# A change to a kernel

A Trainium2 kernel in raw Bass. Each change is traced through the code before it is run; then its result is given, and at the end why.

## The inputs

The reference program's inputs, by name, type and shape:

~~~text
x: float32 [128, 32, 256]
cond_2048: float32 [128, 256]
L0_cond_W_ih: float32 [256, 768]
L0_cond_W_hh: float32 [256, 768]
L0_cond_b_ih: float32 [768]
L0_cond_b_hh: float32 [768]
L1_cond_ada_w: float32 [256, 1536]
L1_cond_ada_b: float32 [1536]
L1_cond_qkv_w: float32 [256, 6144]
L1_cond_qkv_b: float32 [6144]
L1_cond_out_w: float32 [2048, 256]
L1_cond_out_b: float32 [256]
L1_cond_ffn_w1: float32 [256, 1024]
L1_cond_ffn_b1: float32 [1024]
L1_cond_ffn_w2: float32 [1024, 256]
L1_cond_ffn_b2: float32 [256]
L2_cond_W_emb: float32 [256, 512]
L2_cond_b_emb: float32 [512]
L2_cond_g_norm: float32 [256]
L2_cond_W_qkv: float32 [256, 768]
L2_cond_g_q: float32 [16]
L2_cond_g_k: float32 [16]
L2_cond_W_out: float32 [256, 256]
L3_cond_coupling: float32 [256, 256]
L3_cond_bias: float32 [256]
~~~

## The kernel

This version passes the check below. Parts that the changes do not touch are left out, as marked.

~~~python
from contextlib import ExitStack
import concourse.bass as bass
from concourse import mybir
# ... lines 4 to 9 stand in the diff
C = D // P
LOT_B = 16
LOTS = B // LOT_B
LOT = LOT_B * T
G = LOT // P
GB = P // T
H = 16
DH1 = 128
DH2 = D // H
INNER = H * DH1
QUAD = 4
QUADS = H // QUAD
# ... lines 22 to 27 stand in the diff
for _name, _n in (("b_ih", 6), ("b_hh", 6), ("ada_b", 12), ("qkv_b", 48), ("out_b", 2), ("ffn_b1", 8),
                  ("ffn_b2", 2), ("b_emb", 4), ("g_norm", 2), ("bias", 2), ("g_q", 1), ("g_k", 1)):
    ROWS[_name] = (sum(n for _, n in ROWS.values()), _n)
N_ROWS = sum(n for _, n in ROWS.values())
SHIFT1, SCALE1, GATE1, SHIFT2, SCALE2, GATE2, SCALE3, SHIFT3 = range(0, 16, 2)
class Signal:
    def __init__(self, sem, per=0):
        self.sem, self.per = sem, per
    def at(self, turn, k):
        return turn * self.per + k
class Chain:
    def __init__(self, eng, sem):
        self.eng, self.sem, self.base, self.k = eng, sem, 0, 0
# ... lines 41 to 46 left out
def first_fills():
    def qk(q):
        return [(n, QUAD * q + h, "act") for h in range(QUAD) for n in ("q", "k")]
# ... lines 50 to 70 left out
class Ring:
    def __init__(self, fills, banks, filled, emptied, lead=0):
        self.fills, self.banks, self.filled_sem, self.emptied_sem = fills, banks, filled, emptied
# ... lines 74 to 86 left out
    def filled(self, turn, name, i):
        return turn * len(self.fills) + (self.ordinal[(name, i)] + self.lead)
    def emptied(self, turn, name, i):
        return turn * self.per[self.who[(name, i)]] + (self.nth[(name, i)] + self.ahead[self.who[(name, i)]])
    def wait_filled(self, eng, turn, name, i):
        eng.wait_ge(self.filled_sem, self.filled(turn, name, i))
        return self.bank(name, i)
    def wait_emptied(self, eng, turn, name, i):
        eng.wait_ge(self.emptied_sem[self.who[(name, i)]], self.emptied(turn, name, i))
    def wait_free(self, eng, turn, name, i):
        k = self.ordinal[(name, i)] - 1
        same = [j for j in range(len(self.fills)) if (j - k) % len(self.banks) == 0 and j < k]
        if same:
            self.wait_emptied(eng, turn, *self.fills[same[-1]][:2])
        else:
            mine = self.bank(name, i)
            before = [f[:2] for f in self.fills if self.bank(*f[:2]) is mine]
            self.wait_emptied(eng, turn - 1, *before[-1])
        return self.bank(name, i)
CHAIN1, CHAIN2 = 20, 23
def build(nc, A, out):
    with ExitStack() as ctx:
        def sb(name, shape, dt=F32):
            return ctx.enter_context(nc.sbuf_tensor(name, shape, dt))
        def sem(name, per=0):
            return Signal(ctx.enter_context(nc.semaphore(name)), per)
# ... lines 113 to 142 stand in the diff
        h_buf = view("h_buf", 0, 512).rearrange("p (s c b) -> p s c b", s=2, c=C)
        gate_r = view("gate_r", 512, 256).rearrange("p (c b) -> p c b", c=C)
        gate_z = view("gate_z", 768, 256).rearrange("p (c b) -> p c b", c=C)
        one_z = view("one_z", 1024, 256).rearrange("p (c b) -> p c b", c=C)
# ... lines 147 to 154 stand in the diff
        v_tok = view("v_tok", 6144, 2048).rearrange("p (g n) -> p g n", g=G)
        yT = view("yT", 6144, 1024).rearrange("p (c n) -> p c n", c=C)
        x_tok = view("x_tok", 7168, 1024).rearrange("p (g d) -> p g d", g=G)
        prob = view("prob", 8192, 512)
        probT = view("probT", 8704, 2048).rearrange("p (h n) -> p h n", h=H)
        oT = view("oT", 10752, 2048).rearrange("p (h n) -> p h n", h=QUAD)
        x_lot = view("x_lot", 10752, 1024).rearrange("p (c n) -> p c n", c=C)
# ... lines 162 to 174 stand in the diff
        q_of = [view(f"q{i}", 256 * i, 256).rearrange("p (c b) -> p c b", c=C) for i in range(4)]
        p_of = [view(f"p{i}", 1024 + 256 * i, 256).rearrange("p (c b) -> p c b", c=C) for i in range(4)]
        names = ("drive", "tanh", "sq", "v", "base", "q_rise", "q_rise3", "q_twice3", "q_part3", "q_raw",
                 "p_fall", "p_rest", "p_rise", "p_rise3", "p_twice3", "p_part3", "p_raw", "outT")
        net = {n: view(n, 2048 + 256 * k, 256).rearrange("p (c b) -> p c b", c=C) for k, n in enumerate(names)}
# ... lines 180 to 186 stand in the diff
        rstd = sb("rstd", [P, G])
        stats3, mean_var3, spread3, rstd3 = (sb(n, s) for n, s in (("stats3", [P, G, 6]), ("mean_var3", [P, G, 2]), ("spread3", [P, G]), ("rstd3", [P, G])))
        soft_max = sb("soft_max", [P, 2, 16])
        soft_sum = sb("soft_sum", [P, 2, 16])
        soft_inv = sb("soft_inv", [P, 2, 16])
        ss2 = sb("ss2", [P, G, 2 * H])
        rstd2 = sb("rstd2", [P, G, 2 * H])
# ... lines 194 to 196 left out
        lot_w_in, lot_w2_in = sem("lot_w_in"), sem("lot_w2_in")
        consts, ident_step = sem("consts"), sem("ident_step")
        set_filled, set_act, set_dve = sem("set_filled"), sem("set_act"), sem("set_dve")
        set_chain = sem("set_chain")
        gates_ready = sem("gates_ready", 3)
        r_ready, z_ready, n_ready = sem("r_ready", 2), sem("z_ready", 2), sem("n_ready", 2)
        r_used = sem("r_used", 2)
# ... lines 204 to 209 stand in the diff
        ring2 = Ring(fills2, bank[6:8], sem("filled2").sem, {w: sem(w + "_emptied2").sem for w in ("act", "dve")})
        spread_ready, rstd_ready, xn_ready, mod_ready = sem("spread_ready", 2), sem("rstd_ready", 2), sem("xn_ready", 2 * G), sem("mod_ready", 2 * C)
        spread3_ready, rstd3_ready, xn3_ready, mod3_ready = sem("spread3_ready", 1), sem("rstd3_ready", 1), sem("xn3_ready", G), sem("mod3_ready", C)
        exp_ready, probT_ready = sem("exp_ready", QUADS), sem("probT_ready", QUADS)
        exp2_ready, probT2_ready = sem("exp2_ready", G), sem("probT2_ready", G)
        oT_used, y_ready, yT_ready = sem("oT_used", QUADS - 1), sem("y_ready", 2), sem("yT_ready", 4)
# ... lines 216 to 229 left out
        def row(name):
            at, n = ROWS[name]
            return rows[at:at + n, :]
# ... lines 233 to 238 stand in the diff
        set_bank = {n: bank[i % 8] for i, n in enumerate(order)}
        set_who = {n: ("act" if n.startswith("x") and int(n[1:]) % 2 else "dve") for n in order}
        set_ord = {n: i + 1 for i, n in enumerate(order)}
# ... lines 242 to 245 left out
        SET_ACT, SET_DVE = (sum(set_who[n] == w for n in order) for w in ("act", "dve"))
        @block.sync
        def _(sp):
            sp.dma_start(cond, A["cond_2048"]).then_inc(cond_in.sem, 16)
# ... lines 250 to 252 left out
            for name, arg in names.items():
                sp.dma_start(row(name), A[arg].rearrange("(c p) -> c p", p=P)).then_inc(rows_in.sem, 16)
            for name, arg in (("g_q", "L2_cond_g_q"), ("g_k", "L2_cond_g_k")):
                src = A[arg].rearrange("(a o d) -> a o d", a=1, o=1).to_broadcast([1, HC, DH2])
                sp.dma_start(row(name).rearrange("a (h d) -> a h d", d=DH2), src).then_inc(rows_in.sem, 16)
            for i in range(4):
                sp.dma_start(x_rows[:, 8 * i:8 * i + 8, :], A["x"][:, 8 * i:8 * i + 8, :]).then_inc(x_in[i].sem, 16)
                if i == 0:
                    sp.dma_start(coup_rows, A["L3_cond_coupling"].rearrange("(c p) n -> p c n", p=P)).then_inc(coup_in.sem, 16)
            sp.dma_start(ada_w, A["L1_cond_ada_w"].rearrange("(c p) n -> p c n", p=P)).then_inc(ada_in.sem, 16)
            sp.dma_start(w_emb, A["L2_cond_W_emb"].rearrange("(c p) n -> p c n", p=P)).then_inc(emb_in.sem, 16)
            sp.dma_start(w_ih, A["L0_cond_W_ih"].rearrange("(c p) n -> p c n", p=P)).then_inc(gru_in.sem, 16)
# ... lines 265 to 274 stand in the diff
                sp.dma_start(out[:, bass.ds(t, 1), :].rearrange("b t d -> b (t d)"), out_rows).then_inc(out_sent.sem, 16)
                sp.wait_ge(out_sent.sem, out_sent.at(t, 16))
                sp.sem_inc(rows_free.sem, 1)
            sp.wait_ge(out_sent.sem, 16 * T)
        @block.gpsimd
        def _(pool):
            pool.memset(ident[:, :], 0.0).then_inc(ident_step.sem, 1)
            pool.memset(k_mask[:, :], 1.0).then_inc(ident_step.sem, 1)
            pool.memset(minus_half[:, :], -0.5).then_inc(ident_step.sem, 1)
            pool.wait_ge(ident_step.sem, 3)
            pool.affine_select(out=k_mask[:, :], in_=k_mask[:, :], compare_op=ALU.is_ge, fill=0.0,
                               base=0, pattern=[[-DH2, HC]], channel_multiplier=1).then_inc(ident_step.sem, 1)
            pool.wait_ge(ident_step.sem, 4)
            pool.affine_select(out=k_mask[:, :], in_=k_mask[:, :], compare_op=ALU.is_ge, fill=0.0,
                               base=DH2 - 1, pattern=[[DH2, HC]], channel_multiplier=-1).then_inc(consts.sem, 1)
# ... lines 290 to 302 stand in the diff
            def power(src, dst, dst_ready):
                n = src.shape[1]
                pool.tensor_tensor(dst, src, minus_half[:, 0:n], ALU.pow).then_inc(dst_ready.sem, 1)
# ... lines 306 to 308 left out
            def lot(s, r, ahead):
# ... lines 310 to 315 left out
                if s is not None:
                    pool.wait_ge(spread_ready.sem, spread_ready.at(s, 2))
                    power(spread[:, :], rstd[:, :], rstd_ready)
                    if r is not None:
                        pool.wait_ge(ring2.filled_sem, ring2.filled(r, "xo", 1))
                    pool.tensor_tensor(x2_tok, x0_tok, x_tok, ALU.add).then_inc(doubled.sem, 1)
# ... lines 322 to 325 left out
            with pool.Fori(1, LOTS - 1) as s:
# ... lines 327 to 329 left out
            def sum_out(t):
                pool.wait_ge(q_ready.sem, q_ready.at(t, 4 * C + C))
                xt = x_feat[:, :, bass.ds(t, 1), :].rearrange("p c t b -> p c (t b)")
                pool.tensor_tensor(net["outT"], xt, q_of[0], ALU.add).then_inc(outT_ready.sem, 1)
            def rest(t, i):
                pool.wait_ge(p_fall_ready.sem, p_fall_ready.at(t, i + 1))
                pool.tensor_tensor(net["p_rest"], net["p_fall"], p_of[0] if i < 3 else net["p_part3"], ALU.add).then_inc(p_rest_ready.sem, 1)
            def net_step(t, before):
# ... lines 338 to 341 left out
                pool.tensor_tensor(net["p_rise"], p_of[1], p_of[0], ALU.subtract).then_inc(p_rise_ready.sem, 1)
                pool.wait_ge(q_ready.sem, q_ready.at(t, C + C))
                pool.tensor_tensor(net["q_rise"], q_of[1], q_of[0], ALU.subtract).then_inc(q_rise_ready.sem, 1)
# ... lines 345 to 347 left out
                pool.tensor_tensor(net["p_part3"], net["p_rise3"], net["p_twice3"], ALU.add).then_inc(p_part3_ready.sem, 1)
# ... lines 349 to 352 left out
                pool.tensor_tensor(net["q_part3"], net["q_rise3"], net["q_twice3"], ALU.add).then_inc(q_part3_ready.sem, 1)
# ... lines 354 to 359 left out
        def set_fill(pe, name):
            at = order.index(name)
            if at >= 8:
                before = order[at - 8]
                pe.wait_ge({"act": set_act, "dve": set_dve}[set_who[before]].sem, set_emptied[before])
            return set_bank[name]
        @block.tensor
        def _(pe):
            mm = pe.matmul
# ... lines 369 to 400 left out
            pe.wait_ge(set_act.sem, SET_ACT)
            pe.wait_ge(set_dve.sem, SET_DVE)
            def gru_input(par, t):
                xt = lambda c: x_feat[:, c, bass.ds(t, 1), :].rearrange("p t b -> p (t b)") if not isinstance(t, int) else x_feat[:, c, t, :]
                for k, j0 in ((0, 0), (1, 2), (2, 4)):
                    for j in range(2):
                        for c in range(C):
                            last = mm(bank[4 * par + k][:, j * B:(j + 1) * B], w_ih[:, c, (j0 + j) * P:(j0 + j + 1) * P], xt(c),
                                      start=(j == 0 and c == 0), stop=(k == 2 and j == 1 and c == 1), skip_group_check=True)
                return last
            def gru_hidden(par, t):
                pe.wait_ge(h_ready.sem, h_ready.at(t, 2))
                for k, j0 in ((0, 0), (3, 4), (1, 2)):
                    for c in range(C):
                        for j in range(2):
                            last = mm(bank[4 * par + k][:, j * B:(j + 1) * B], w_hh[:, c, (j0 + j) * P:(j0 + j + 1) * P], h_buf[:, par, c, :],
# ... lines 417 to 419 left out
            with pe.Fori(0, T // 2 - 1) as i:
                gru_hidden(0, i * 2)
                gru_input(1, i * 2 + 1)
                gru_hidden(1, i * 2 + 1)
                gru_input(0, i * 2 + 2)
# ... lines 425 to 431 stand in the diff
                    return ring.bank(name, i)
                return ring.wait_free(pe, s, name, i)
            def to_tokens(ring, s, name, src):
                for j in range(2):
                    ps = begin(ring, s, name, j)
                    for gg in range(2):
                        for c in range(C):
                            last = pe.transpose(ps[:, gg * D + c * P:gg * D + (c + 1) * P], src[:, c, (2 * j + gg) * P:(2 * j + gg + 1) * P], ident[:, :])
                    last.then_inc(ring.filled_sem, 1)
            def to_features(ring, s, name, src):
                for c in range(C):
                    ps = begin(ring, s, name, c)
# ... lines 444 to 465 stand in the diff
                for g in range(G):
                    for h in range(QUAD):
                        for b in range(GB):
                            tok = slice(g * P + b * T, g * P + (b + 1) * T)
                            at_col = (g * QUAD + h) * T
                            last = mm(ps[b * T:(b + 1) * T, at_col:at_col + T], qT[:, h, tok], kT[:, h, tok], start=True, stop=True)
                last.then_inc(ring1.filled_sem, 1)
            def attend(s, q):
                pe.wait_ge(probT_ready.sem, probT_ready.at(s, q + 1))
                ring1.wait_emptied(pe, s, "v", G * q + G - 1)
                for h in range(QUAD):
                    ps = begin(ring1, s, "o", QUAD * q + h)
                    for g in range(G):
                        last = mm(ps[:, g * P:(g + 1) * P], v_tok[:, g, h * DH1:(h + 1) * DH1], probT[:, g * QUAD + h, :], start=True, stop=True)
                    last.then_inc(ring1.filled_sem, 1)
            def project_out(s, q):
                for h in range(QUAD):
                    ring1.wait_emptied(pe, s, "o", QUAD * q + h)
                    for c in range(C):
                        last = mm(y_bank[c][:, :], w_out[:, QUAD * q + h, c * P:(c + 1) * P], oT[:, h, :],
                                  start=(q == 0 and h == 0), stop=(q == QUADS - 1 and h == QUAD - 1))
                last.then_inc((oT_used if q < QUADS - 1 else y_ready).sem, 1)
            def mlp(s, ahead):
                for m in range(MLP // P):
                    project(s, "h", m, w_f1[:, :, m * P:(m + 1) * P])
                if ahead is not None:
                    lead_tokens(ahead)
                for m in range(MLP // P):
                    ring1.wait_emptied(pe, s, "h", m)
# ... lines 495 to 505 left out
            def project2(r):
                for g in range(G):
# ... lines 508 to 510 left out
                    last.then_inc(ring2.filled_sem, 1)
            def turn2(r, g):
# ... lines 513 to 516 left out
                last.then_inc(ring2.filled_sem, 1)
            def values2(r, g):
# ... lines 519 to 521 left out
                last.then_inc(ring2.filled_sem, 1)
            def scores2(r, g):
# ... lines 524 to 529 left out
                last.then_inc(ring2.filled_sem, 1)
            def attend2(r, g):
# ... lines 532 to 538 left out
                last.then_inc(ring2.filled_sem, 1)
            def project_out2(r, g):
# ... lines 541 to 544 left out
                last.then_inc(ring2.filled_sem, 1)
            def lot(s, r, ahead):
# ... lines 547 to 550 left out
                if s is not None:
                    pe.wait_ge(mod_ready.sem, mod_ready.at(s, C))
# ... lines 553 to 591 left out
                if s is not None:
                    pe.wait_ge(xn_ready.sem, xn_ready.at(s, 2 * G))
                    to_features(ring1, s, "m2", xn)
                    pe.wait_ge(mod_ready.sem, mod_ready.at(s, 2 * C))
# ... lines 596 to 602 left out
            lot(None, LOTS - 1, None)
            ring2.wait_emptied(pe, LOTS - 1, "xo", 1)
# ... lines 605 to 609 left out
            def net_step(t, before):
                for i in range(4):
# ... lines 612 to 614 left out
                    for j in range(C):
                        last = mm(pair[j][:, 0:B], ident[:, :], net["drive"][:, j, :], start=True, stop=False, skip_group_check=True)
# ... lines 617 to 619 left out
                    for j in range(C):
                        mm(pair[j][:, 0:B], minus_ident, p_of[i][:, j, :], start=False, stop=False, skip_group_check=True)
                    for k in range(C):
                        pe.wait_ge(tanh_ready.sem, tanh_ready.at(t, C * i + k + 1))
                        for j in range(C):
                            last = mm(pair[j][:, 0:B], coupT[:, k, j * P:(j + 1) * P], net["tanh"][:, k, :], start=False, stop=(k == C - 1), skip_group_check=True)
                            if k == C - 1:
                                last.then_inc(coupled.sem, 1)
# ... lines 628 to 633 stand in the diff
                net_step(2 * i + 2, 2 * i + 1)
            net_step(T - 1, T - 2)
            turn_out(T - 1)
        @block.scalar
        def _(act):
# ... lines 639 to 641 left out
            for i in range(1, X_PAIRS, 2):
                ps = filled_set(f"x{i}")
                act.activation(x_feat[:, :, 2 * i:2 * i + 2, :], ps[:, :].rearrange("p (c t b) -> p c t b", c=C, t=2), ACT.Copy).then_inc(set_act.sem, 1)
            act.wait_ge(set_dve.sem, SET_DVE)
            with act.Fori(0, T // 2) as i:
                for par in range(2):
                    t = i * 2 + par
                    act.wait_ge(gates_ready.sem, gates_ready.at(t, 1))
                    for c in range(C):
                        act.activation(gate_r[:, c, :], bank[4 * par][:, c * B:(c + 1) * B], ACT.Sigmoid, bias=bsum[:, c:c + 1]).then_inc(r_ready.sem, 1)
                    act.wait_ge(gates_ready.sem, gates_ready.at(t, 3))
                    for c in range(C):
                        act.activation(gate_z[:, c, :], bank[4 * par + 1][:, c * B:(c + 1) * B], ACT.Sigmoid, bias=bsum[:, 2 + c:3 + c]).then_inc(z_ready.sem, 1)
                    for c in range(C):
                        act.wait_ge(pre_ready.sem, pre_ready.at(t, c + 1))
                        act.activation(cand[:, c, :], pre_n[:, c, :], ACT.Tanh).then_inc(n_ready.sem, 1)
                        if c == 0:
                            act.wait_ge(z_ready.sem, z_ready.at(t, 2))
                            act.activation(one_z, gate_z, ACT.Copy, scale=-1.0, bias=1.0).then_inc(one_z_ready.sem, 1)
            act.wait_ge(x_added.sem, T + 2)
            act.wait_ge(zeroed.sem, 2)
            act.sem_inc(ring2.emptied_sem["act"], 2)
# ... lines 664 to 666 left out
            def stage(s):
                if not isinstance(s, int) or s > 0:
                    act.wait_ge(ring1.filled_sem, ring1.filled(s - 1, "m2", 1))
                    act.activation(tick[:, 3:4], minus_half[:, 0:1], ACT.Copy)
                for c in range(C):
                    act.activation(x_lot[:, c, :].rearrange("p (b t) -> p b t", t=T),
                                   x_feat[:, c, :, bass.ds(s * LOT_B, LOT_B)].rearrange("p t b -> p b t"), ACT.Copy).then_inc(staged.sem, 1)
            def lead(s):
                if not isinstance(s, int) or s > 0:
# ... lines 676 to 681 stand in the diff
                for h in range(QUAD * q, QUAD * q + QUAD):
                    for name, dst, k in (("q", qT, h), ("k", kT, H + h)):
                        empty(ring1, s, name, h, dst[:, h % QUAD, :], 512, ACT.Identity, bias=column("qkv_b", k))
# ... lines 685 to 687 left out
            def outputs(s, q):
                if q > 0:
                    act.wait_ge(oT_used.sem, oT_used.at(s, q))
                for h in range(QUAD * q, QUAD * q + QUAD):
                    empty(ring1, s, "o", h, oT[:, h % QUAD, :], 512, ACT.Identity, bias=column("qkv_b", 2 * H + h))
            def project2(r):
                for g in range(G):
                    empty(ring2, r, "qk", g, qk2[:, g, :], 512, ACT.Copy)
# ... lines 696 to 698 left out
                    act.activation(qk_sq, qk2[:, g, :], ACT.Square).then_inc(sq_ready.sem, 1)
            def values2(r, g):
                ps = ring2.wait_filled(act, r, "v", g)
                for c in range(C):
                    ins = act.activation(v_diag[c], ps[:, c * P:(c + 1) * P].rearrange("p (h d) -> p h d", d=DH2), ACT.Copy)
                ins.then_inc(ring2.emptied_sem["act"], 1)
            def lot(s, r, ahead):
# ... lines 706 to 709 left out
                for q in range(QUADS):
                    if s is not None:
                        exps(prob, (ring1.emptied_sem["dve"], ring1.emptied(s, "s", q)), exp_ready, DH1)
# ... lines 713 to 718 left out
                    if r is not None:
                        exps(prob2, (ring2.emptied_sem["dve"], ring2.emptied(r, "s", q)), exp2_ready, DH2)
# ... lines 721 to 741 left out
            ring2.wait_emptied(act, LOTS - 1, "xo", 1)
            def send_out(t):
                act.wait_ge(turned.sem, turned.at(t, 1))
                act.wait_ge(rows_free.sem, rows_free.at(t, 1))
                act.activation(out_rows, bank[4][:, 0:D], ACT.Copy).then_inc(out_ready.sem, 1)
# ... lines 747 to 754 left out
            def net_step(t, before, ahead):
                for i in range(4):
# ... lines 757 to 767 left out
                    if i == 1:
                        act.activation(net["p_twice3"], p_of[2], ACT.Copy, scale=2 / 3).then_inc(p_twice3_ready.sem, 1)
                        act.wait_ge(p_rise_ready.sem, p_rise_ready.at(t, 1))
                        act.activation(net["p_rise3"], net["p_rise"], ACT.Copy, scale=1 / 3).then_inc(p_rise3_ready.sem, 1)
                    if i == 2:
                        act.activation(net["q_twice3"], q_of[2], ACT.Copy, scale=2 / 3).then_inc(q_twice3_ready.sem, 1)
                        act.wait_ge(q_rise_ready.sem, q_rise_ready.at(t, 1))
                        act.activation(net["q_rise3"], net["q_rise"], ACT.Copy, scale=1 / 3).then_inc(q_rise3_ready.sem, 1)
                        if before is not None:
                            send_out(before)
            act.activation(minus_ident, ident[:, :], ACT.Copy, scale=-1.0).then_inc(minus_ready.sem, 1)
# ... lines 779 to 787 left out
        def _(dve):
# ... lines 789 to 796 left out
            dve.tensor_copy(col[:, :], ps[:, 256:256 + N_ROWS]).then_inc(set_dve.sem, 1)
            dve.wait_ge(set_dve.sem, 1)
# ... lines 799 to 802 left out
            dve.tensor_copy(coupT[:, :, :].rearrange("p c n -> p (c n)"), ps[:, :]).then_inc(set_dve.sem, 1)
            for i in range(0, X_PAIRS, 2):
                ps = filled_set(f"x{i}")
                dve.tensor_copy(x_feat[:, :, 2 * i:2 * i + 2, :], ps[:, :].rearrange("p (c t b) -> p c t b", c=C, t=2)).then_inc(set_dve.sem, 1)
            for j in range(16):
# ... lines 808 to 815 left out
                if j % 4 == 3:
                    ins.then_inc(set_dve.sem, 1)
# ... lines 818 to 821 left out
            dve.wait_ge(set_act.sem, SET_ACT)
            for c in range(C):
                dve.tensor_copy(h_buf[:, 0, c, :], condT[:, c, :]).then_inc(h_ready.sem, 1)
            dve.wait_ge(lot_w2_in.sem, 16)
            for c in range(C):
                ins = dve.tensor_tensor(w_out2[:, c, c * P:(c + 1) * P], w_out2[:, c, c * P:(c + 1) * P], ident[:, :], ALU.add)
                if c == C - 1:
                    ins.then_inc(set_dve.sem, 1)
                else:
                    link(ins)
            with dve.Fori(0, T // 2) as i:
                for par in range(2):
                    t = i * 2 + par
                    dve.wait_ge(gates_ready.sem, gates_ready.at(t, 2))
                    for c in range(C):
                        dve.wait_ge(r_ready.sem, r_ready.at(t, c + 1))
                        dve.scalar_tensor_tensor(pre_n[:, c, :], bank[4 * par + 3][:, c * B:(c + 1) * B], column("b_hh", 4 + c), gate_r[:, c, :],
                                                 ALU.add, ALU.mult).then_inc(r_used.sem, 1)
                    for c in range(C):
                        dve.wait_ge(r_used.sem, r_used.at(t, c + 1))
                        dve.scalar_tensor_tensor(pre_n[:, c, :], bank[4 * par + 2][:, c * B:(c + 1) * B], column("b_ih", 4 + c), pre_n[:, c, :],
                                                 ALU.add, ALU.add).then_inc(pre_ready.sem, 1)
                    dve.wait_ge(z_ready.sem, z_ready.at(t, 2))
                    dve.tensor_tensor(z_h, gate_z, h_buf[:, par], ALU.mult).then_inc(z_h_ready.sem, 1)
# ... lines 846 to 849 left out
                    dve.wait_ge(x_added.sem, x_added.at(t, 1))
                    for c in range(C):
                        dve.wait_ge(prod_ready.sem, prod_ready.at(t, c + 1))
                        dve.tensor_tensor(h_buf[:, 1 - par, c, :], cand[:, c, :], z_h[:, c, :], ALU.add).then_inc(h_ready.sem, 1)
# ... lines 854 to 868 left out
            def normalise(s, k, src):
                moments(src, stats, mean_var, one)
                dve.tensor_scalar(spread[:, :], mean_var[:, :, 1], EPS, None, ALU.add).then_inc(spread_ready.sem, 1)
# ... lines 872 to 875 left out
            def normalise3(r):
                moments(x2_tok, stats3, mean_var3, two)
                two.link(dve.tensor_tensor(spread3[:, :], mean_var3[:, :, 0], mean_var3[:, :, 0], ALU.mult))
                dve.scalar_tensor_tensor(spread3[:, :], spread3[:, :], EPS, mean_var3[:, :, 1], ALU.add, ALU.add).then_inc(spread3_ready.sem, 1)
# ... lines 880 to 882 left out
            def modulate(ring, turn, name, dst, lot_of, scale, shift, ready):
                for c in range(C):
                    ps = ring.wait_filled(dve, turn, name, c)
                    dve.tensor_tensor(tokens(dst[:, c, :]), tokens(ps[:, :]), of_lot(scale, c, lot_of), ALU.mult).then_inc(ring.emptied_sem["dve"], 1)
                    ring.wait_emptied(dve, turn, name, c)
                    dve.tensor_tensor(tokens(dst[:, c, :]), tokens(dst[:, c, :]), of_lot(shift, c, lot_of), ALU.add).then_inc(ready.sem, 1)
# ... lines 889 to 892 left out
            def softmax(ring, turn, k, layer, prob, exp_ready, probT_ready, chain, before_turn):
                ps = ring.wait_filled(dve, turn, "s", k)
                chain.link(dve.tensor_reduce(soft_max[:, layer, :], heads(ps[:, :]), AX_X, ALU.max))
                dve.tensor_tensor(heads(prob), heads(ps[:, :]), per_head(soft_max[:, layer, :]), ALU.subtract).then_inc(ring.emptied_sem["dve"], 1)
                dve.wait_ge(exp_ready.sem, exp_ready.at(turn, k + 1))
                chain.link(dve.tensor_reduce(soft_sum[:, layer, :], heads(prob), AX_X, ALU.add))
# ... lines 899 to 901 left out
                for b in range(GB):
                    rows_b = slice(b * T, (b + 1) * T)
                    ins = dve.transpose(probT[rows_b, :, b * T:(b + 1) * T], heads(prob)[rows_b, :, :])
                ins.then_inc(probT_ready.sem, 1)
            def values(s, q):
                for g in range(G):
                    ps = ring1.wait_filled(dve, s, "v", G * q + g)
                    dve.tensor_copy(v_tok[:, g, :], ps[:, :]).then_inc(ring1.emptied_sem["dve"], 1)
            def gate(s, which, bias, k):
                dve.wait_ge(y_ready.sem, y_ready.at(s, which + 1))
                for c in range(C):
                    dve.scalar_tensor_tensor(tokens(yT[:, c, :]), tokens(y_bank[c][:, :]), column(bias, c), of_lot(k, c, s),
                                             ALU.add, ALU.mult).then_inc(yT_ready.sem, 1)
            def add_tokens(ring, turn, name, dst, other):
                for j in range(2):
                    ps = ring.wait_filled(dve, turn, name, j)
                    pair = slice(2 * j, 2 * j + 2)
                    dve.tensor_tensor(dst[:, pair, :].rearrange("p g d -> p (g d)"), ps[:, :],
                                      other[:, pair, :].rearrange("p g d -> p (g d)"), ALU.add).then_inc(ring.emptied_sem["dve"], 1)
                ring.wait_emptied(dve, turn, name, 1)
# ... lines 922 to 928 stand in the diff
                    two.link(dve.tensor_reduce(ss2[:, g, :], qk_sq.rearrange("p (h d) -> p h d", d=DH2), AX_X, ALU.add))
                    dve.tensor_scalar(ss2[:, g, :], ss2[:, g, :], 1.0 / DH2, EPS, ALU.mult, ALU.add).then_inc(ss2_ready.sem, 1)
            def norm_heads(r, g):
                dve.wait_ge(rstd2_ready.sem, rstd2_ready.at(r, g + 1))
                qk = qk2[:, g, :].rearrange("p (h d) -> p h d", d=DH2)
                dve.tensor_tensor(qk, qk, rstd2[:, g, :].rearrange("p (h o) -> p h o", o=1).to_broadcast([P, 2 * H, DH2]), ALU.mult)\
                   .then_inc(qkn_ready.sem, 1)
            def widen(r, g):
# ... lines 937 to 939 left out
                dve.tensor_scalar(q2T[:, g % 2, :, :].rearrange("p c n -> p (c n)"), ps[:, 0:D], column("g_q"), None, ALU.mult)
                for c in range(C):
                    for b in range(GB):
                        src = ps[:, D + c * P + b * T:D + c * P + (b + 1) * T].rearrange("p (o t) -> p o t", o=1).to_broadcast([P, HC, T])
                        mask = k_mask[:, :].rearrange("p (h o) -> p h o", o=1).to_broadcast([P, HC, T])
                        ins = dve.tensor_tensor(k_wide[:, c, b, :, :], src, mask, ALU.mult)
                ins.then_inc(ring2.emptied_sem["dve"], 1)
            def add_out2(r, g):
                ps = ring2.wait_filled(dve, r, "w", g)
                dve.tensor_tensor(x2_tok[:, g, :], ps[:, 0:D], x2_tok[:, g, :], ALU.add).then_inc(ring2.emptied_sem["dve"], 1)
            def lot(s, r, ahead):
# ... lines 951 to 962 left out
                for q in range(QUADS):
# ... lines 964 to 968 left out
                    if r is not None:
# ... lines 970 to 973 left out
                        def last_turned2(q=q):
                            if s is not None:
                                ring1.wait_filled(dve, s, "o", QUAD * q + QUAD - 1)
                            elif q > 0:
                                ring2.wait_filled(dve, r, "o", q - 1)
                        softmax(ring2, r, q, 1, prob2, exp2_ready, probT2_ready, two, last_turned2)
                    if s is not None and q < QUADS - 1:
                        ring1.wait_filled(dve, s, "o", QUAD * q + QUAD - 1)
                        values(s, q + 1)
                if s is not None:
                    gate(s, 0, "out_b", GATE1)
                    add_tokens(ring1, s, "y", x_tok, x0_tok)
                if r is not None:
                    add_out2(r, QUADS - 1)
                if s is not None:
                    normalise(s, 1, x_tok)
                    modulate(ring1, s, "m2", xm, s, SCALE2, SHIFT2, mod_ready)
# ... lines 991 to 994 left out
                assert s is None or ahead is None or one.k == CHAIN1, one.k
                assert r is None or two.k == CHAIN2, two.k
# ... lines 997 to 999 left out
            with dve.Fori(1, LOTS - 1) as s:
                lot(s, s - 1, s + 1)
# ... lines 1002 to 1007 stand in the diff
            def net_step(t):
                for i in range(4):
                    dve.wait_ge(q_ready.sem, q_ready.at(t, C * i + C))
                    dve.wait_ge(p_rest_ready.sem, p_rest_ready.at(t, i + 1))
                    if i < 3:
                        dve.scalar_tensor_tensor(p_of[i + 1], q_of[i], STEP[i] * EPSILON, net["p_rest"], ALU.mult, ALU.add).then_inc(p_ready.sem, 1)
                    else:
                        dve.scalar_tensor_tensor(net["p_raw"], q_of[3], STEP[i] * EPSILON, net["p_rest"], ALU.mult, ALU.add).then_inc(p_raw_ready.sem, 1)
                    for c in range(C):
                        dve.wait_ge(q_sq_ready.sem, q_sq_ready.at(t, C * i + c + 1))
                        dve.scalar_tensor_tensor(net["v"][:, c, :], net["sq"][:, c, :], -3.0 - (1 / STEP[3] if i == 3 else 0.0), q_of[i][:, c, :], ALU.add, ALU.mult).then_inc(v_ready.sem, 1)
# ... lines 1019 to 1023 left out
                    for c in range(C):
                        dve.wait_ge(v_ready.sem, v_ready.at(t, C * i + c + 1))
                        dve.scalar_tensor_tensor(net["base"][:, c, :], net["v"][:, c, :], -STEP[i] / 3, (q_of[0] if i < 3 else net["q_part3"])[:, c, :],
                                                 ALU.mult, ALU.add).then_inc(base_ready.sem, 1)
                    for c in range(C):
# ... lines 1029 to 1031 left out
                        dve.scalar_tensor_tensor(dst[:, c, :], bank[2 * (i % 2) + c][:, 0:B], STEP[i], net["base"][:, c, :], ALU.mult, ALU.add)\
# ... lines 1033 to 1060 left out
~~~

## The check

Each version is built for the chip and then run in the instruction-level simulator with its race detector on. The run must end, and the outputs must be finite and agree with the reference within bounds. A version can fail by a data race, a semaphore race, a deadlock, NaN or inf, wrong values, a read of memory that it has not written, or a refusal by the build. The simulator fills memory that was never written with NaN and refuses most reads of bytes that still belong to an earlier tile.

## Change 1, to the kernel above

~~~diff
--- before.py
+++ after.py
@@ -4,6 +4,7 @@
 ALU = mybir.AluOpType
 ACT = mybir.ActivationFunctionType
 F32 = mybir.dt.float32
+F32R = mybir.dt.float32r
 AX_X = mybir.AxisListType.X
 B, T, D = 128, 32, 256
 P = 128
@@ -22,6 +23,10 @@
 MLP = 4 * D
 HC = P // DH2
 EPS = 1e-6
+PIECE = 512
+PARTS = 3
+UNIT = PARTS * C
+PIECES = QUADS * UNIT
 DT, EPSILON, ALPHA, BETA, CLAMP = 0.01, 0.08, 0.7, 0.8, 20.0
 STEP = (DT / 2, DT / 2, DT, DT / 6)
 ROWS = {}
@@ -113,30 +118,33 @@
         bank = [ctx.enter_context(nc.psum_tensor(f"bank{i}", [P, 512], F32)) for i in range(8)]
         y_bank = bank[4:6]
         x_feat = sb("x_feat", [P, C, T, B])
-        w_qkv = sb("w_qkv", [P, C, 3 * INNER])
+        w_ring = sb("w_ring", [P, 2, UNIT, 2, PIECE], F32R)
+        xm_high, xm_low = sb("xm_high", [P, C, LOT], F32R), sb("xm_low", [P, C, LOT], F32R)
         w_out = sb("w_out", [P, H, D])
         w_f1 = sb("w_f1", [P, C, MLP])
         w_f2 = sb("w_f2", [P, MLP // P, D])
         w_qkv2 = sb("w_qkv2", [P, C, 3 * D])
         w_out2 = sb("w_out2", [P, C, D])
-        coupT = sb("coupT", [P, C, D])
         mod = sb("mod", [P, 16, B])
         col = sb("col", [P, N_ROWS])
         bsum = sb("bsum", [P, 4])
         ident = sb("ident", [P, P])
-        condT = sb("condT", [P, C, B])
         k_mask = sb("k_mask", [P, HC])
         minus_half = sb("minus_half", [P, 2 * H])
-        arena = sb("arena", [P, 22144])
+        ARENA = 21120
+        arena = sb("arena", [P, ARENA])
         def view(name, at, size):
-            assert at + size <= 22144
+            assert at + size <= ARENA
             return arena[:, at:at + size]
+        kept = view("kept", 10752, C * (D + B))
+        coupT = kept[:, 0:C * D].rearrange("p (c n) -> p c n", c=C)
+        condT = kept[:, C * D:].rearrange("p (c b) -> p c b", c=C)
         x_rows = view("x_rows", 0, T * D).rearrange("p (t d) -> p t d", t=T)
-        ada_w = view("ada_w", 8192, 3072).rearrange("p (c n) -> p c n", c=C)
-        w_emb = view("w_emb", 11264, 1024).rearrange("p (c n) -> p c n", c=C)
-        coup_rows = view("coup_rows", 12288, 512).rearrange("p (c n) -> p c n", c=C)
-        w_ih = view("w_ih", 12800, 1536).rearrange("p (c n) -> p c n", c=C)
-        w_hh = view("w_hh", 14336, 1536).rearrange("p (c n) -> p c n", c=C)
+        ada_w = view("ada_w", 16384, 3072).rearrange("p (c n) -> p c n", c=C)
+        w_emb = view("w_emb", 19456, 1024).rearrange("p (c n) -> p c n", c=C)
+        coup_rows = view("coup_rows", 20480, 512).rearrange("p (c n) -> p c n", c=C)
+        w_ih = view("w_ih", 11520, 1536).rearrange("p (c n) -> p c n", c=C)
+        w_hh = view("w_hh", 13056, 1536).rearrange("p (c n) -> p c n", c=C)
         cond = view("cond", 15872, 256)
         rows = view("rows", 16128, 128)
         gq_row = view("gq_row", 16256, 128)
@@ -147,8 +155,12 @@
         z_h = view("z_h", 1280, 256).rearrange("p (c b) -> p c b", c=C)
         pre_n = view("pre_n", 1536, 256).rearrange("p (c b) -> p c b", c=C)
         cand = view("cand", 1792, 256).rearrange("p (c b) -> p c b", c=C)
+        plain = [view("plain0", 2048, PIECES // 2 * PIECE), view("plain1", 14592, PIECES // 2 * PIECE)]
+        split_out = view("split_out", 8192, 4 * PIECE).rearrange("p (s a n) -> p s a n", s=2, a=2).bitcast(F32R)
+        no_low = view("no_low", 10240, PIECE)
         x0_tok = view("x0_tok", 0, 1024).rearrange("p (g d) -> p g d", g=G)
-        xm = view("xm", 1024, 1024).rearrange("p (c n) -> p c n", c=C)
+        xm = view("xm", 6144, 1024).rearrange("p (c n) -> p c n", c=C)
+        xm_sum = view("xm_sum", 11776, 1024).rearrange("p (c n) -> p c n", c=C)
         qT = view("qT", 2048, 2048).rearrange("p (h n) -> p h n", h=QUAD)
         kT = view("kT", 4096, 2048).rearrange("p (h n) -> p h n", h=QUAD)
         hT = view("hT", 2048, 4096).rearrange("p (m n) -> p m n", m=MLP // P)
@@ -162,13 +174,13 @@
         xn = view("xn", 10752, 1024).rearrange("p (g d) -> p g d", g=G)
         xn3 = view("xn3", 11776, 1024).rearrange("p (g d) -> p g d", g=G)
         x2_tok = view("x2_tok", 12800, 1024).rearrange("p (g d) -> p g d", g=G)
-        xm3 = view("xm3", 13824, 1024).rearrange("p (c n) -> p c n", c=C)
-        qk2 = view("qk2", 14848, 2048).rearrange("p (g n) -> p g n", g=G)
-        q2T = view("q2T", 16896, 512).rearrange("p (s c n) -> p s c n", s=2, c=C)
-        prob2 = view("prob2", 17408, 512)
+        xm3 = view("xm3", 1024, 1024).rearrange("p (c n) -> p c n", c=C)
+        qk2 = view("qk2", 13824, 2048).rearrange("p (g n) -> p g n", g=G)
+        q2T = view("q2T", 15872, 512).rearrange("p (s c n) -> p s c n", s=2, c=C)
+        prob2 = view("prob2", 16384, 512)
         qk_sq = prob2
-        k_wide = view("k_wide", 17920, 2048).rearrange("p (c b h t) -> p c b h t", c=C, b=GB, h=HC)
-        V_WIDE = 19968
+        k_wide = view("k_wide", 16896, 2048).rearrange("p (c b h t) -> p c b h t", c=C, b=GB, h=HC)
+        V_WIDE = 18944
         v_wide = view("v_wide", V_WIDE, 2048).rearrange("p (h n) -> p h n", h=H)
         v_diag = [arena[:, V_WIDE + c * HC * P:V_WIDE + c * HC * P + HC * (P + DH2)].rearrange("p (h n) -> p h n", h=HC)[:, :, 0:DH2]
                   for c in range(C)]
@@ -180,7 +192,7 @@
         minus_ident = view("minus_ident", 7168, P)
         out_rows = view("out_rows", 8192, 256)
         o2T = sb("o2T", [P, C, P])
-        tick = sb("tick", [P, 4])
+        tick, pool_tick = sb("tick", [P, 4]), sb("pool_tick", [P, 2])
         stats = sb("stats", [P, G, 6])
         mean_var = sb("mean_var", [P, G, 2])
         spread = sb("spread", [P, G])
@@ -204,6 +216,10 @@
         pre_ready, one_z_ready = sem("pre_ready", 2), sem("one_z_ready", 1)
         z_h_ready, prod_ready = sem("z_h_ready", 1), sem("prod_ready", 2)
         h_ready, x_added = sem("h_ready", 2), sem("x_added", 1)
+        plain_in, kept_out, kept_in = sem("plain_in"), sem("kept_out"), sem("kept_in")
+        high_split, low_split, split_sent = sem("high_split", 1), sem("low_split", 1), [sem(f"split_sent{i}", 16) for i in range(2)]
+        unit_in = [sem(f"unit_in{i}", 16 * QUADS // 2) for i in range(2)]
+        xm_ready, xm_high_ready = sem("xm_ready", C), sem("xm_high_ready", C)
         staged = sem("staged", C)
         fills1, fills2 = first_fills(), second_fills()
         ring1 = Ring(fills1, bank[0:4], sem("filled1").sem, {w: sem(w + "_emptied1").sem for w in ("act", "dve")}, lead=4)
@@ -233,6 +249,8 @@
         def column(name, k=0):
             at, _ = ROWS[name]
             return col[:, at + k:at + k + 1]
+        w_parts = nc.dram_tensor("w_parts", (P, PIECES, 2, PIECE), F32).ap()
+        kept_rows = nc.dram_tensor("kept_rows", (P, C * (D + B)), F32).ap()
         block = ctx.enter_context(nc.Block())
         X_PAIRS = T // 2
         order = ["turn", "coup"] + [f"x{i}" for i in range(X_PAIRS)] + [f"mod{i}" for i in range(4)]
@@ -265,10 +283,44 @@
             sp.dma_start(w_hh, A["L0_cond_W_hh"].rearrange("(c p) n -> p c n", p=P)).then_inc(gru_in.sem, 16)
             sp.dma_start(w_out2[:, :, :], A["L2_cond_W_out"].rearrange("(c p) n -> p c n", p=P)).then_inc(lot_w2_in.sem, 16)
             sp.dma_start(w_qkv2[:, :, :], A["L2_cond_W_qkv"].rearrange("(c p) n -> p c n", p=P)).then_inc(lot_w_in.sem, 16)
-            sp.dma_start(w_qkv[:, :, :], A["L1_cond_qkv_w"].rearrange("(c p) n -> p c n", p=P)).then_inc(lot_w_in.sem, 16)
             sp.dma_start(w_out[:, :, :], A["L1_cond_out_w"].rearrange("(h p) n -> p h n", p=P)).then_inc(lot_w_in.sem, 16)
             sp.dma_start(w_f1[:, :, :], A["L1_cond_ffn_w1"].rearrange("(c p) n -> p c n", p=P)).then_inc(lot_w_in.sem, 16)
             sp.dma_start(w_f2[:, :, :], A["L1_cond_ffn_w2"].rearrange("(m p) n -> p m n", p=P)).then_inc(lot_w_in.sem, 16)
+            sp.wait_ge(set_act.sem, SET_ACT)
+            sp.wait_ge(set_dve.sem, SET_DVE)
+            sp.dma_start(kept_rows, kept).then_inc(kept_out.sem, 16)
+            w_src = A["L1_cond_qkv_w"].rearrange("(c p) n -> p c n", p=P)
+            for q in range(QUADS):
+                for part in range(PARTS):
+                    at = (q % 2 * PARTS + part) * C * PIECE
+                    at_col = part * INNER + q * PIECE
+                    sp.dma_start(plain[q // 2][:, at:at + C * PIECE].rearrange("p (c n) -> p c n", c=C), w_src[:, :, at_col:at_col + PIECE])\
+                      .then_inc(plain_in.sem, 16)
+            for par in range(2):
+                sp.sem_inc(split_sent[par].sem, 16)
+            with sp.Fori(0, PIECES // 2) as i:
+                for par in range(2):
+                    t = 2 * i + par
+                    sp.wait_ge(low_split.sem, low_split.at(t, 1))
+                    sp.dma_start(w_parts[:, bass.ds(t, 1), :, :].rearrange("p t a n -> p (t a) n"), split_out[:, par, :, :].bitcast(F32)).then_inc(split_sent[par].sem, 16)
+            for par in range(2):
+                sp.wait_ge(split_sent[par].sem, split_sent[par].at(PIECES // 2, 16))
+            sp.wait_ge(kept_out.sem, 16)
+            def unit(q):
+                sp.dma_start(w_ring[:, q % 2, :, :, :].bitcast(F32), w_parts[:, q * UNIT:(q + 1) * UNIT, :, :]).then_inc(unit_in[q % 2].sem, 16)
+            def lot_units(s, last):
+                for q in range(QUADS):
+                    if last and q >= QUADS - 2:
+                        break
+                    ring1.wait_filled(sp, s, "v", G * q + G - 1)
+                    unit((q + 2) % QUADS)
+            unit(0)
+            unit(1)
+            with sp.Fori(0, LOTS - 1) as s:
+                lot_units(s, False)
+            lot_units(LOTS - 1, True)
+            ring1.wait_filled(sp, LOTS - 1, "m2", 1)
+            sp.dma_start(kept, kept_rows).then_inc(kept_in.sem, 16)
             sp.sem_inc(rows_free.sem, 1)
             with sp.Fori(0, T) as t:
                 sp.wait_ge(out_ready.sem, out_ready.at(t, 1))
@@ -290,13 +342,35 @@
             pool.affine_select(out=ident[:, :], in_=ident[:, :], compare_op=ALU.not_equal, fill=1.0,
                                base=0, pattern=[[-1, P]], channel_multiplier=1).then_inc(consts.sem, 1)
             pool.sem_inc(x_added.sem, 2)
-            with pool.Fori(0, T // 2) as i:
+            def add_state(t, par):
+                pool.wait_ge(h_ready.sem, h_ready.at(t, 4))
+                xt = x_feat[:, :, bass.ds(t, 1), :].rearrange("p c t b -> p c (t b)")
+                pool.tensor_tensor(xt, xt, h_buf[:, 1 - par], ALU.add).then_inc(x_added.sem, 1)
+            def take_wait(k):
+                pool.tensor_tensor(pool_tick[:, k:k + 1], minus_half[:, 0:1], minus_half[:, 0:1], ALU.add)
+            def split(t, turn, par, half, k):
+                w = plain[half][:, bass.ds(k * PIECE, PIECE)]
+                pool.wait_ge(split_sent[par].sem, split_sent[par].at(turn, 16))
+                take_wait(0)
+                pool.tensor_tensor(split_out[:, par, 0, :], w, no_low, ALU.subtract).then_inc(high_split.sem, 1)
+                pool.wait_ge(high_split.sem, high_split.at(t, 1))
+                take_wait(1)
+                pool.tensor_tensor(split_out[:, par, 1, :], w, split_out[:, par, 0, :].bitcast(F32), ALU.subtract).then_inc(low_split.sem, 1)
+            pool.wait_ge(plain_in.sem, 16 * QUADS * PARTS)
+            pool.memset(no_low, 0.0).then_inc(ident_step.sem, 1)
+            pool.wait_ge(ident_step.sem, 5)
+            for half in range(2):
+                with pool.Fori(0, PIECES // 4) as i:
+                    for par in range(2):
+                        t = i * 2 + (half * (PIECES // 2) + par)
+                        add_state(t, par)
+                        split(t, i + half * (PIECES // 4), par, half, i * 2 + par)
+            with pool.Fori(PIECES // 2, T // 2) as i:
                 for par in range(2):
-                    t = i * 2 + par
-                    pool.wait_ge(h_ready.sem, h_ready.at(t, 4))
-                    xt = x_feat[:, :, bass.ds(t, 1), :].rearrange("p c t b -> p c (t b)")
-                    pool.tensor_tensor(xt, xt, h_buf[:, 1 - par], ALU.add).then_inc(x_added.sem, 1)
+                    add_state(i * 2 + par, par)
             pool.wait_ge(x_added.sem, T + 2)
+            for par in range(2):
+                pool.wait_ge(split_sent[par].sem, split_sent[par].at(PIECES // 2, 16))
             pool.memset(probT, 0.0).then_inc(zeroed.sem, 1)
             pool.memset(v_wide, 0.0).then_inc(zeroed.sem, 1)
             pool.wait_ge(zeroed.sem, 2)
@@ -425,7 +499,7 @@
             gru_hidden(0, T - 2)
             gru_input(1, T - 1)
             gru_hidden(1, T - 1)
-            pe.wait_ge(lot_w_in.sem, 16 * 5)
+            pe.wait_ge(lot_w_in.sem, 16 * 4)
             pe.wait_ge(set_dve.sem, SET_DVE + 1)
             def begin(ring, s, name, i):
                 if isinstance(s, int) and s < 0:
@@ -444,22 +518,29 @@
                     for g in range(G):
                         last = pe.transpose(ps[:, g * P:(g + 1) * P], src[:, g, c * P:(c + 1) * P], ident[:, :])
                     last.then_inc(ring.filled_sem, 1)
+            def project_split(ps, wide, narrow):
+                last_pass = (C - 1, 1, 0)
+                for c in range(C):
+                    for n, w in ((0, 0), (0, 1), (1, 0)):
+                        last = mm(ps[:, :], narrow(c, n), wide(c, w), start=((c, n, w) == (0, 0, 0)), stop=((c, n, w) == last_pass))
+                last.then_inc(ring1.filled_sem, 1)
+            def xm_part(c, part, at=slice(0, LOT)):
+                return (xm_low if part else xm_high)[:, c, at]
             def project(s, name, i, w):
                 ps = begin(ring1, s, name, i)
                 for c in range(C):
                     last = mm(ps[:, :], w[:, c, :], xm[:, c, :], start=(c == 0), stop=(c == C - 1))
                 last.then_inc(ring1.filled_sem, 1)
             def q_and_k(s, q):
-                for h in range(QUAD * q, QUAD * q + QUAD):
-                    project(s, "q", h, w_qkv[:, :, h * DH1:(h + 1) * DH1])
-                    project(s, "k", h, w_qkv[:, :, INNER + h * DH1:INNER + (h + 1) * DH1])
+                pe.wait_ge(unit_in[q % 2].sem, unit_in[q % 2].at(s, 16 * (q // 2 + 1)))
+                for h in range(QUAD):
+                    for part, name in ((0, "q"), (1, "k")):
+                        ps = begin(ring1, s, name, QUAD * q + h)
+                        project_split(ps, xm_part, lambda c, n: w_ring[:, q % 2, part * C + c, n, h * DH1:(h + 1) * DH1])
             def values(s, q):
                 for g in range(G):
                     ps = begin(ring1, s, "v", G * q + g)
-                    for c in range(C):
-                        last = mm(ps[:, :], xm[:, c, g * P:(g + 1) * P], w_qkv[:, c, 2 * INNER + q * 512:2 * INNER + (q + 1) * 512],
-                                  start=(c == 0), stop=(c == C - 1))
-                    last.then_inc(ring1.filled_sem, 1)
+                    project_split(ps, lambda c, n: w_ring[:, q % 2, 2 * C + c, n, :], lambda c, n: xm_part(c, n, slice(g * P, (g + 1) * P)))
             def scores(s, q):
                 ring1.wait_emptied(pe, s, "k", QUAD * q + QUAD - 1)
                 ps = begin(ring1, s, "s", q)
@@ -628,6 +709,7 @@
                     if i == 1 and before is not None:
                         turn_out(before)
             pe.wait_ge(minus_ready.sem, 1)
+            pe.wait_ge(kept_in.sem, 16)
             net_step(0, None)
             with pe.Fori(0, T // 2 - 1) as i:
                 net_step(2 * i + 1, 2 * i)
@@ -676,6 +758,9 @@
                     act.wait_ge(doubled.sem, doubled.at(s - 1, 1))
                 for j in range(2):
                     empty(ring1, s - 1, "xin", j, x0_tok[:, 2 * j:2 * j + 2, :].rearrange("p g d -> p (g d)"), 512, ACT.Copy)
+                for c in range(C):
+                    act.wait_ge(xm_ready.sem, xm_ready.at(s, c + 1))
+                    act.activation(xm_high[:, c, :], xm_sum[:, c, :], ACT.Copy).then_inc(xm_high_ready.sem, 1)
             def q_and_k(s, q):
                 if q > 0:
                     ring1.wait_filled(act, s, "s", q - 1)
@@ -922,7 +1007,10 @@
             def lead(s):
                 ring1.wait_emptied(dve, s - 1, "xin", 1)
                 normalise(s, 0, x0_tok)
-                modulate(ring1, s - 1, "m1", xm, s, SCALE1, SHIFT1, mod_ready)
+                modulate(ring1, s - 1, "m1", xm_sum, s, SCALE1, SHIFT1, xm_ready)
+                for c in range(C):
+                    dve.wait_ge(xm_high_ready.sem, xm_high_ready.at(s, c + 1))
+                    dve.tensor_tensor(xm_low[:, c, :], xm_sum[:, c, :], xm_high[:, c, :].bitcast(F32), ALU.subtract).then_inc(mod_ready.sem, 1)
             def sum_squares(r):
                 for g in range(G):
                     dve.wait_ge(sq_ready.sem, sq_ready.at(r, g + 1))
@@ -1002,6 +1090,7 @@
             lot(LOTS - 1, LOTS - 2, None)
             lot(None, LOTS - 1, None)
             ring2.wait_emptied(dve, LOTS - 1, "xo", 1)
+            dve.wait_ge(kept_in.sem, 16)
             for c in range(C):
                 dve.tensor_copy(q_of[0][:, c, :], condT[:, c, :]).then_inc(q_ready.sem, 1)
             dve.tensor_copy(p_of[0], condT[:, :, :]).then_inc(p_ready.sem, 1)
~~~

### Trace

1. Hunks in order.
 - F32R and PIECE=512, PARTS=3, UNIT=6, PIECES=24 are added.
 - `w_qkv` becomes `w_ring` plus `xm_high`/`xm_low`; `coupT`/`condT` move into arena view `kept`; the arena shrinks to 21120 and setup weights move.
 - New views are `plain`, `split_out`, `no_low`, `xm_sum`; `xm`, `xm3`, `qk2`, `q2T`, `prob2`, `k_wide` and `v_wide` move.
 - New: `pool_tick`, eleven semaphores, DRAM `w_parts` and `kept_rows`.
 - SP gains save, load, split-store, unit and restore DMAs; Pool splits weights inside the GRU loop.
 - PE waits for 4 weight DMAs and does three-pass projections; Act writes `xm_high`, DVE writes `xm_low`; PE and DVE wait on `kept_in`.

2. Space. `w_ring` is 2*6*2*512*4 = 49152 B, equal to the removed `w_qkv`. `xm_high` and `xm_low` add 8192, `pool_tick` 8. Removed: 2048 + 1024 + 4096. Net +1032 B. The printed tensors: 32768+49152+8192+16384+8192+8192+6144+2048+8192+1064 = 140328, arena 84480, `o2T` 1024, small ones about 1752: 227584 B. The old printed total of 226552 B was accepted, so the 208 KiB figure after DMA scratch is not the limit here; against 224 KiB (229376 B) about 1.8 KB remains for padding and for left-out lines 194-196. It appears to fit.

3. Arena during setup and GRU. `x_rows` 0-8192, `kept` 10752-11520, `w_ih` 11520-13056, `w_hh` 13056-14592, `cond`/`rows`/`gq_row` 15872-16384, `ada_w` to 19456, `w_emb` to 20480, `coup_rows` to 20992: disjoint. `plain0` 2048-8192 and `plain1` 14592-20736 overwrite only setup data, after `sp.wait_ge(set_act.sem, SET_ACT)` and the DVE twin. GRU scratch ends at 2048, and `split_out` and `no_low` fill 8192-10752. `v_diag` for c=1 ends at 18944+1024+8*144 = 21120, exactly ARENA. Closed.

4. Split loop. `split_sent` starts at 16 by `sp.sem_inc`; Pool's turn 0 waits 16. For t=0, par 0: high, wait `high_split` 1, low, `low_split` 1; SP waits 1 and stores. For t=12: half 1, i=0, turn 6, waits 6*16+16 = 112 = 16 + six stores. For t=23: turn 11 waits 192. The end waits `at(12,16)` = 208 = 16+12*16. Each semaphore has one store in flight, since the next store needs a split that waited on it, as the DMA sharing rule requires. `no_low` is covered by `ident_step` 5 (three memsets, one select, this memset). Closed.

5. Can the GRU and splitting block each other? Pool first waits `plain_in` 192 = 12 DMAs; those need only the setup counts. DVE's `x_added` wait is then merely delayed. `add_state` covers t=0..23 in two halves and 24..31 in `Fori(12, 16)`; half*12 is even, so par matches t. No cycle.

6. Piece order. `plain` stores (q%2*3+part)*2+c, so the global piece is q*6+part*2+c; `unit(q)` copies pieces q*6..q*6+5, and PE uses `part * C + c` and `2 * C + c`. For q and k, weights are the stationary 128 columns and xm the moving 512; for v, xm is stationary with 128 tokens. Passes are high*high, high*low, low*high; `last_pass` (1,1,0) is the real last one. The precision is high plus low residual, so values should stay near fp32.

7. Operand legality. Both matmul operands are F32R. Splits, Act's Copy and DVE's subtract write F32R. The Trainium skill says a float32r destination makes a DMA a cast and casts need the GpSimd queue; the SP loads and stores `.bitcast(F32)`, so they are plain copies. Whether the builder wants a float32r producer for `w_ring` is not shown. Pool touches only SBUF.

8. Unit ring. `unit_in` per parity is 32 a lot. Lot s, q=0 waits 32s+16; q=2 waits 32s+32. SP refills slot q%2 after v of q is filled, loading (q+2)%4. The last lot stops at q=2. For s=0: 0,1 preloaded, 2,3 after v of 0,1, then 0,1 for s=1. Counts match. The refill is safe if q and k of unit q precede its v fill; the fill order stands in lines left out.

9. `xm_sum` 11776-12800 overlaps `oT` and `xn3`. DVE writes it in `lead`, after the attention's `oT` reads, since staging for a later lot waits for m2 filled. Act's read ends before `xm_high_ready`, DVE's before `mod_ready`. A later `xn3` depends on `spread3` from DVE, which appears to follow in the next turn. Rewriting `xm_high` follows `xm_ready`, hence m1 fills issued after the previous lot's v matmuls. Closed by `ring.wait_filled(dve, turn, name, c)`, apart from unprinted lot order.

10. Does Act now block in `lead`? It waits for DVE's m1, which needs PE and `xn`, whose statistics come through Pool. `xin` was emptied just above in the same function. The printed code gives Act no earlier duty left undone; the writer of `xn` is in lines 872-875, unseen.

11. `xm` 6144 overlaps `yT`. m2 is written after `add_tokens` has seen the y transposes; the second `gate` waits `y_ready`, after all h matmuls. `xm3` at 1024 takes the old place of `xm`; the final `p_of` copies come after xo. Closed. PE's `16 * 4` matches w_qkv2, w_out, w_f1, w_f2.

12. `kept`. Restore waits for m2 fill 1 of the last lot, the last reader of `xn` at 10752; PE and DVE wait `kept_in`, so net reads are safe. Save: `sp.dma_start(kept_rows, kept)`; Act's first `stage` writes `x_lot` at 10752. Is the save's read finished? Only SP waits `kept_out`, and Act does not wait for SP after that. Act waits `zeroed`, after Pool waited the full `plain_in` and `split_sent`. Those DMAs follow the save on the same SP queue, with 128 partitions and so k=16 on the same engines. The Trainium skill states that when a later descriptor completes an earlier one in its queue has finished reading, though not writing. The save's hazard is a read, so it is ordered on the chip; whether the detector credits that rule is open.

13. Weighing: counts, layouts and lifetimes close. The riskiest new access is Act's `x_lot` write over `kept`, closed by Pool's `split_sent` waits through queue read order; a detector that ignores it would report a data race first. Next is a refusal over float32r producers or space. The forecast is a pass, with moderate confidence.

Verdict before the run: it passes the check (chance of passing: 62 in 100).

### Result

The version passed the check.

## Why change 1 passed

A near version failed with a semaphore race:

~~~text
SemaphoreRace: SP (I-117) increments semaphore 134:split_sent from 48 to 64 and is not ordered after Pool (I-218)'s wait for it >= 48, which can be met by SP (I-109) (incremented it to 48) and also by this update: on hardware the wait may pass after either.
~~~

From that version to this one:

~~~diff
--- before.py
+++ after.py
@@ -218,5 +218,5 @@
         h_ready, x_added = sem("h_ready", 2), sem("x_added", 1)
         plain_in, kept_out, kept_in = sem("plain_in"), sem("kept_out"), sem("kept_in")
-        high_split, low_split, split_sent = sem("high_split", 1), sem("low_split", 1), sem("split_sent", 16)
+        high_split, low_split, split_sent = sem("high_split", 1), sem("low_split", 1), [sem(f"split_sent{i}", 16) for i in range(2)]
         unit_in = [sem(f"unit_in{i}", 16 * QUADS // 2) for i in range(2)]
         xm_ready, xm_high_ready = sem("xm_ready", C), sem("xm_high_ready", C)
@@ -297,11 +297,13 @@
                     sp.dma_start(plain[q // 2][:, at:at + C * PIECE].rearrange("p (c n) -> p c n", c=C), w_src[:, :, at_col:at_col + PIECE])\
                       .then_inc(plain_in.sem, 16)
-            sp.sem_inc(split_sent.sem, 32)
+            for par in range(2):
+                sp.sem_inc(split_sent[par].sem, 16)
             with sp.Fori(0, PIECES // 2) as i:
                 for par in range(2):
                     t = 2 * i + par
                     sp.wait_ge(low_split.sem, low_split.at(t, 1))
-                    sp.dma_start(w_parts[:, bass.ds(t, 1), :, :].rearrange("p t a n -> p (t a) n"), split_out[:, par, :, :].bitcast(F32)).then_inc(split_sent.sem, 16)
-            sp.wait_ge(split_sent.sem, split_sent.at(PIECES, 32))
+                    sp.dma_start(w_parts[:, bass.ds(t, 1), :, :].rearrange("p t a n -> p (t a) n"), split_out[:, par, :, :].bitcast(F32)).then_inc(split_sent[par].sem, 16)
+            for par in range(2):
+                sp.wait_ge(split_sent[par].sem, split_sent[par].at(PIECES // 2, 16))
             sp.wait_ge(kept_out.sem, 16)
             def unit(q):
@@ -347,7 +349,7 @@
             def take_wait(k):
                 pool.tensor_tensor(pool_tick[:, k:k + 1], minus_half[:, 0:1], minus_half[:, 0:1], ALU.add)
-            def split(t, par, half, k):
+            def split(t, turn, par, half, k):
                 w = plain[half][:, bass.ds(k * PIECE, PIECE)]
-                pool.wait_ge(split_sent.sem, split_sent.at(t, 16))
+                pool.wait_ge(split_sent[par].sem, split_sent[par].at(turn, 16))
                 take_wait(0)
                 pool.tensor_tensor(split_out[:, par, 0, :], w, no_low, ALU.subtract).then_inc(high_split.sem, 1)
@@ -363,9 +365,11 @@
                         t = i * 2 + (half * (PIECES // 2) + par)
                         add_state(t, par)
-                        split(t, par, half, i * 2 + par)
+                        split(t, i + half * (PIECES // 4), par, half, i * 2 + par)
             with pool.Fori(PIECES // 2, T // 2) as i:
                 for par in range(2):
                     add_state(i * 2 + par, par)
             pool.wait_ge(x_added.sem, T + 2)
+            for par in range(2):
+                pool.wait_ge(split_sent[par].sem, split_sent[par].at(PIECES // 2, 16))
             pool.memset(probT, 0.0).then_inc(zeroed.sem, 1)
             pool.memset(v_wide, 0.0).then_inc(zeroed.sem, 1)
~~~

The riskiest place is the reuse of `split_out[:, par]`, which SP is still storing to `w_parts` when Pool wants to overwrite it. The near version kept one `split_sent`, raised to 32 by `sem_inc`. Pool's wait at t=2 is 2*16+16 = 48, meant to be met by store 0 (32 to 48). Store 1 needs only `low_split` 2, so it can be in flight beside store 0. Counting by value, I-109 is likely store 0 and I-117 store 1: the message says the update from 48 to 64 is not ordered after the wait and can also meet it.

The passing version gives each parity its own semaphore, started at 16. Store t=2 waits `low_split` 3, which follows Pool's wait for 32 on parity 0, so each semaphore has one store in flight. The deciding rule is in the message and also in the Trainium skill's DMA page: two DMAs in flight must not share a semaphore on which a wait counts only the first, since the second's early engine completions fill the first's count. On a chip Pool could overwrite bytes being read (not run).

The diff also adds Pool's waits for 208 before `probT` is zeroed; `probT` (8704 to 10752) overlaps `split_out` (8192 to 10240). The near message does not speak of that.

The trace in hindsight. The forecast was right. Step 4 decided it: it counted one store in flight per semaphore, with 16, 112, 192 and 208 all correct on recount. The byte sum of step 2 (227584) also recounts. Step 13 ranked the `x_lot` write over `kept` above the split ring, where the near version broke. The result settles that the build accepted the float32r operands and the space, and that the detector reported nothing on `kept`; it does not settle the queue read order on a chip. Steps 8, 9 and 10 rested partly on left-out lines.

To carry over. Where a loop stores from two alternating buffers by DMA, check that no two stores in flight raise the same semaphore where a wait counts only one of them, and that any later write over those buffers, unless by a DMA whose packets follow the stores' in the same rings, is ordered after the last stores, as by a wait for their full counts or for that of a later DMA in the same queue on the same engines.
